# A change to a kernel

A Trainium2 kernel in raw Bass. Each change is traced through the code before it is run; then its result is given, and at the end why.

## The inputs

From the reference program:

~~~python
kernel_name = 'mk_adj_ffn_d2_adj_r2_8a4814'
~~~

The reference program's inputs, by name, type and shape:

~~~text
x: float32 [128, 128, 128]
adj: int32 [128, 128, 128]
L0_gnn_Wq: float32 [128, 128]
L0_gnn_Wk: float32 [128, 128]
L0_gnn_Wv: float32 [128, 128]
L0_gnn_ln1_w: float32 [128]
L0_gnn_ln1_b: float32 [128]
L0_gnn_W1: float32 [128, 128]
L0_gnn_b1: float32 [128]
L0_gnn_ln2_w: float32 [128]
L0_gnn_ln2_b: float32 [128]
L0_gnn_W2: float32 [128, 128]
L0_gnn_b2: float32 [128]
L0_gnn_lnf_w: float32 [128]
L0_gnn_lnf_b: float32 [128]
L0_ffn_W1: float32 [128, 512]
L0_ffn_b1: float32 [512]
L0_ffn_Wg: float32 [512, 8]
L0_ffn_bg: float32 [8]
L0_ffn_Wd: float32 [8, 512, 128]
L0_ffn_bd: float32 [8, 128]
L1_gnn_Wq: float32 [128, 128]
L1_gnn_bq: float32 [128]
L1_gnn_Wk: float32 [128, 128]
L1_gnn_bk: float32 [128]
L1_gnn_Wv: float32 [128, 128]
L1_gnn_bv: float32 [128]
L1_gnn_Wo: float32 [128, 128]
L1_gnn_bo: float32 [128]
L1_ffn_gate_w: float32 [128, 8]
L1_ffn_gate_b: float32 [8]
L1_ffn_W1: float32 [8, 128, 256]
L1_ffn_b1: float32 [8, 256]
L1_ffn_W2: float32 [8, 256, 128]
L1_ffn_b2: float32 [8, 128]
~~~

## The kernel

This version passes the check below. Parts that the changes do not touch are left out, as marked.

~~~python
import math
from contextlib import ExitStack
import concourse.bass as bass
from concourse import mybir
F32 = mybir.dt.float32
BF16 = mybir.dt.bfloat16
I32 = mybir.dt.int32
U32 = mybir.dt.uint32
ALU = mybir.AluOpType
ACT = mybir.ActivationFunctionType
AX = mybir.AxisListType
P = 128
TILES = 4
# ... lines 14 to 20 stand in the diff
C = HID // P
HALF = HID // 2
HEADS = 4
DK = P // HEADS
QK_SCALE = 1.0 / math.sqrt(DK + 1e-09)
ROW = P + 4
MEAN, RSTD, G0, G1 = P, P + 1, P + 2, P + 3
CLASSES = {"gnn0": EXPERTS, "gnn1": EXPERTS * EXPERTS}
USED = {"gnn0": EXPERTS, "gnn1": EXPERTS * (EXPERTS - 1) // 2}
WEIGHTS = [
    "L0_gnn_Wq", "L0_gnn_Wk", "L0_gnn_Wv", "L0_gnn_ln1_w", "L0_gnn_ln1_b", "L0_gnn_W1", "L0_gnn_b1",
    "L0_gnn_ln2_w", "L0_gnn_ln2_b", "L0_gnn_W2", "L0_gnn_b2", "L0_gnn_lnf_w", "L0_gnn_lnf_b",
    "L0_ffn_W1", "L0_ffn_b1", "L0_ffn_Wg", "L0_ffn_bg", "L0_ffn_Wd", "L0_ffn_bd",
    "L1_gnn_Wq", "L1_gnn_bq", "L1_gnn_Wk", "L1_gnn_bk", "L1_gnn_Wv", "L1_gnn_bv", "L1_gnn_Wo", "L1_gnn_bo",
    "L1_ffn_gate_w", "L1_ffn_gate_b", "L1_ffn_W1", "L1_ffn_b1", "L1_ffn_W2", "L1_ffn_b2",
]
RANKING = ("rank_all", "base", "rank_own", "rank", "slot")
GATE0 = ("logit", "top", "diff", "index", "class", "inv", "onehot", "recip", "ex", "sum", "weights") + RANKING
# ... lines 39 to 68 stand in the diff
def bf16_parts(value):
    import numpy as np
    parts, rest = [], np.float32(value)
    for _ in range(3):
        part = (rest.view(np.uint32) & np.uint32(0xFFFF0000)).view(np.float32)
# ... lines 74 to 76 left out
def build(nc, x, adj, w, out):
    batches = x.shape[0]
    tokens = batches * P
    groups = batches // TILES
# ... lines 81 to 89 stand in the diff
            return ctx.enter_context(nc.sbuf_tensor(name, shape, dt))
        def lane_sb(name, shape, dt=F32):
            return [sb(f"{name}_{lane}", shape, dt) for lane in LANES]
        def sem(name):
            return ctx.enter_context(nc.semaphore(name))
        class Signal:
            def __init__(self, name, step=1):
                self.sems = [sem(f"{name}_{lane}") for lane in LANES]
                self.events, self.step, self.base, total = EVENTS[name], step, {}, CREDIT
                for phase in PHASES:
                    self.base[phase] = total
                    total += len(self.events.get(phase, ())) * iters[phase]
            def __getitem__(self, lane):
                return self.sems[lane]
            def nth(self, phase, i, event):
                names = self.events[phase]
                return (i * len(names) + (self.base[phase] + names.index(event) + 1)) * self.step
            def before(self, phase, i, event):
                names = self.events[phase]
                return (i * len(names) + (self.base[phase] + names.index(event) + 1 - len(names))) * self.step
            def end(self, phase):
                return (self.base[phase] + len(self.events.get(phase, ())) * iters[phase]) * self.step
# ... lines 112 to 116 left out
        ids_len = {g: CLASSES[g] * tokens + blocks["exp" + g[-1]] * P for g in CLASSES}
        ids = {g: dram(f"ids_{g}", (ids_len[g], 1), I32) for g in CLASSES}
        row_parts = dram("row_parts", (3, 3, P), BF16)
        out_bias = {"exp0": dram("bd_parts", (3, EXPERTS, P), BF16), "exp1": dram("b2_parts", (3, EXPERTS, P), BF16)}
        hid_bias = {"exp0": dram("b1_parts0", (3, C, P), BF16), "exp1": dram("b1_parts1", (3, EXPERTS * 2, P), BF16)}
# ... lines 122 to 124 left out
        adj_g = group(adj.rearrange("b p f -> (b p) f"))
        rows_g = {"gnn0": group(rows1), "gnn1": group(rows3)}
        ident = sb("ident", [P, P])
# ... lines 128 to 134 left out
        ones3 = sb("ones3", [3, P], BF16)
# ... lines 136 to 139 left out
        NB = max(blocks.values())
# ... lines 141 to 160 left out
        f0_w1 = sb("f0_w1", [P, HID])
        gate_w = {"gnn0": sb("f0_wg", [P, C, EXPERTS]), "gnn1": sb("f1_wg", [P, 1, EXPERTS])}
        gate_b = {"gnn0": sb("f0_bg", [1, TILES, EXPERTS]), "gnn1": sb("f1_bg", [1, TILES, EXPERTS])}
        b10 = sb("b10", [3, C, P], BF16)
        base = sb("base", [P, 64])
        cnt_i, cnt_s = sb("cnt_i", [64, 1], I32), sb("cnt_s", [64, 1], I32)
        nblk, ends = sb("nblk", [64, 1]), sb("ends", [64, 1])
        b_w = sb("b_w", [1, NB], I32)
        t_off = {p: sb(f"t_off_{p}", [1, NB], I32) for p in ("exp0", "exp1")}
        t_lo = {p: sb(f"t_lo_{p}", [1, NB], I32) for p in ("exp0", "exp1")}
# ... lines 171 to 178 stand in the diff
        var_eps, rstd_t = lane_sb("var_eps_t", [P, TILES]), lane_sb("rstd_t", [P, TILES])
        z = lane_sb("z", [P, TILES, P])
        zT = lane_sb("zT", [P, W])
        flat_z = [t[:, :, :].rearrange("p t f -> p (t f)") for t in z]
        past = flat_z[0][0:64, 0:NB]
        b_cls, b_off, b_tmp = flat_z[1][0:1, 0:NB], flat_z[2][0:1, 0:NB], flat_z[3][0:1, 0:NB]
        xnT = lane_sb("xnT", [P, W])
        qT, kT = lane_sb("qT", [P, W]), lane_sb("kT", [P, W])
# ... lines 187 to 193 stand in the diff
        hidden = prob
        v = [t[:, 1, :, :] for t in probT]
        th = [t[:, 2, :, :] for t in probT]
        sw = [t[:, 3, :, :] for t in probT]
        den = lane_sb("den", [P, TILES])
# ... lines 199 to 201 left out
        logit, top, ediff, t_half, t_inv = (lane_sb(n, [P, TILES, EXPERTS])
                                            for n in ("logit", "top", "ediff", "t_half", "t_inv"))
# ... lines 204 to 208 left out
        slot, number = lane_sb("slot", [P, TILES], I32), lane_sb("number", [P, TILES], I32)
        onehot = lane_sb("onehot", [P, TILES, 64], BF16)
        ranks = [t[:, 0:2, :].rearrange("p a b -> p (a b)") for t in hn]
        row_in = [[sb(f"row_in_{lane}_{r}", [P, ROW]) for r in ROUNDS] for lane in LANES]
        id_in = [[sb(f"id_in_{lane}_{r}", [P, 1], I32) for r in ROUNDS] for lane in LANES]
# ... lines 214 to 225 stand in the diff
        passed = sem("wait_passed")
        loaded, consts, prep_pe, prep_dve = (sem(n) for n in ("weights_loaded", "consts_ready", "prep_products",
                                                              "prep_vector_steps"))
        parts_out, parts_in, cleared = sem("bias_parts_written"), sem("bias_parts_read"), sem("lists_cleared")
        plan_pe, plan_dve = sem("plan_products"), sem("plan_vector_steps")
# ... lines 231 to 237 stand in the diff
        ve_ready, rstd = Signal("var_eps"), Signal("rstd")
        pooled, vector = Signal("pooled"), Signal("vector")
# ... lines 240 to 262 left out
        ] + [
            (bias_in[:, j, :], vrow(n)) for j, n in enumerate(("L0_gnn_b1", "L0_gnn_b2", "L1_gnn_bo"))
        ]
        LOADED = 16 * len(weight_loads)
# ... lines 267 to 289 stand in the diff
            for dst, src in weight_loads:
                sp.dma_start(dst, src).then_inc(loaded, 16)
            def load(phase, src, i):
                for lane in LANES:
                    sp.wait_ge(normed[lane], normed.before(phase, i, "0"))
                    sp.sem_inc(passed, 1)
                    sp.wait_ge(pooled[lane], pooled.before(phase, i, "kept"))
# ... lines 297 to 304 stand in the diff
                    sp.sem_inc(passed, 1)
                    sp.dma_start(rows_g[phase][i * NL + lane], y_out[lane][:, :, :]).then_inc(stored[lane], 16)
            def gnn(phase, src):
                load(phase, src, 0)
                if iters[phase] > 1:
                    with sp.Fori(1, iters[phase]) as i:
                        load(phase, src, i)
                        store(phase, i - 1)
# ... lines 313 to 373 stand in the diff
            for dst, at, n in ((out_bias["exp0"], V_BD, EXPERTS), (out_bias["exp1"], V_B2, EXPERTS),
                               (hid_bias["exp0"], V_B10, C), (hid_bias["exp1"], V_B11, 2 * EXPERTS)):
                sp.dma_start(dst.rearrange("j e f -> e j f"), vec_parts[at:at + n, :, :]).then_inc(parts_out, 16)
            sp.wait_ge(parts_out, 16 * 5)
            sp.dma_start(b10[:, :, :], hid_bias["exp0"]).then_inc(parts_in, 16)
# ... lines 379 to 391 left out
        def _(pool):
# ... lines 393 to 436 left out
            def gate_steps(phase, i):
                for lane in LANES:
                    rstd_of(phase, lane, i, "gate", eps_tile, y_out[lane][:, :, RSTD], y_out[lane][:, :, RSTD])
                for lane in LANES:
                    pool.wait_ge(vector[lane], vector.nth(phase, i, "slot"))
                    pool.sem_inc(passed, 1)
# ... lines 443 to 445 left out
                for lane in LANES:
                    pool.wait_ge(numbered[lane], numbers(phase, i))
                    pool.tensor_tensor(number[lane][:, :], number[lane][:, :], number_step[:, :], ALU.add)\
                        .then_inc(pooled[lane], 1)
            pool.wait_ge(consts, CONSTS)
            pool.wait_ge(cleared, 16 * N_CLEAR)
            with pool.Fori(0, iters["gnn0"]) as i:
# ... lines 453 to 459 stand in the diff
                        .then_inc(pooled[lane], 1)
                for lane in LANES:
                    pool.wait_ge(pooled[lane], pooled.before("gnn0", i, "y"))
                    pool.wait_ge(x_loaded[lane], x_loaded.nth("gnn0", i, "x"))
                    pool.tensor_tensor(x_res[lane][:, :, :], x_in[lane][:, :, :],
                                       lnf_b[:, :].unsqueeze(1).to_broadcast((P, TILES, P)), ALU.add)\
                        .then_inc(pooled[lane], 1)
                for k in ("1", "2", "3"):
                    for lane in LANES:
                        rstd_of("gnn0", lane, i, k, eps_tile if k == "3" else eps4_tile)
                for lane in LANES:
                    pool.wait_ge(normed[lane], normed.nth("gnn0", i, "3"))
                    pool.tensor_tensor(hn[lane][:, :, :], z[lane][:, :, :],
                                       lnf_w[:, :].unsqueeze(1).to_broadcast((P, TILES, P)), ALU.mult)\
                        .then_inc(pooled[lane], 1)
                    pool.wait_ge(pooled[lane], pooled.nth("gnn0", i, "scaled"))
                    pool.wait_ge(stored[lane], stored.before("gnn0", i, "y"))
                    pool.tensor_tensor(y_out[lane][:, :, 0:P], hn[lane][:, :, :], x_res[lane][:, :, :], ALU.add)\
                        .then_inc(pooled[lane], 1)
# ... lines 479 to 486 stand in the diff
                                        bounds_check=tokens - 1, oob_is_err=False).then_inc(gathered[lane], 16)
            def put_back(phase, i, r, lane):
                pool.wait_ge(vector[lane], vector.nth(phase, i, f"out{r}"))
                pool.sem_inc(passed, 1)
                pool.indirect_dma_start({"exp0": x2, "exp1": out_rows}[phase],
# ... lines 492 to 515 stand in the diff
            for lane in LANES:
                fixed(pool.iota(number[lane][:, :], [[P, TILES]], base=lane * W, channel_multiplier=1))
            pool.wait_ge(consts, CONSTS + NL)
            with pool.Fori(0, iters["gnn1"]) as i:
# ... lines 520 to 526 stand in the diff
                        .then_inc(pooled[lane], 1)
                    pool.wait_ge(pooled[lane], pooled.nth("gnn1", i, "mask"))
                    pool.tensor_tensor(no_edge1[lane][:, :, :], no_edge[lane][:, :, :],
                                       off_diag[:, :].unsqueeze(1).to_broadcast((P, TILES, P)), ALU.mult)\
                        .then_inc(pooled[lane], 1)
                for lane in LANES:
                    pool.wait_ge(vector[lane], vector.before("gnn1", i, "y"))
                    pool.wait_ge(x_loaded[lane], x_loaded.nth("gnn1", i, "x"))
                    pool.sem_inc(passed, 1)
                    pool.tensor_copy(x_res[lane][:, :, :], x_in[lane][:, :, :]).then_inc(pooled[lane], 1)
                gate_steps("gnn1", i)
# ... lines 538 to 544 stand in the diff
            pe.wait_ge(loaded, LOADED)
            b0, b1, b2, b3 = bank[0][0], bank[0][1], bank[1][0], bank[1][1]
            pe.transpose(b0[:, 0:NCOL], rows[:, :], ident[0:NCOL, 0:NCOL])
            pe.matmul(b1[:, 0:P], wq0[:, :], wk0[:, :], start=True, stop=True)
            pe.transpose(b2[:, 0:P], wv0[:, :], ident[:, :])
            pe.transpose(b2[:, P:2 * P], w10[:, :], ident[:, :])
            pe.transpose(b2[:, 2 * P:3 * P], w20[:, :], ident[:, :]).then_inc(prep_pe, 1)
# ... lines 552 to 596 left out
            def plan(phase):
                n, nb = CLASSES[phase], blocks["exp" + phase[-1]]
                at = 0 if phase == "gnn0" else PLAN_STEPS["gnn0"]
# ... lines 600 to 607 left out
            with pe.Fori(0, iters["gnn0"]) as i:
# ... lines 609 to 646 left out
                for c in range(C):
                    for lane in LANES:
                        if c == 0:
                            pe.wait_ge(copied[lane], copied.nth("gnn0", i, "gate"))
                        if c >= 2:
                            pe.wait_ge(activated[lane], activated.nth("gnn0", i, f"hid{c - 2}"))
                        pe.matmul(bank[lane][1 - c % 2][:, :], f0_w1[:, c * P:(c + 1) * P], xnT[lane][:, :],
                                  start=True, stop=True).then_inc(product[lane], 1)
                for lane in LANES:
                    pe.wait_ge(activated[lane], activated.nth("gnn0", i, f"hid{C - 1}"))
                    logits("gnn0", i, lane, lambda c, t: hidden[lane][:, c, t, :], C)
                for lane in LANES:
# ... lines 659 to 697 stand in the diff
            with pe.Fori(0, iters["gnn1"]) as i:
                for lane in LANES:
                    pe.wait_ge(vector[lane], vector.before("gnn1", i, "base"))
                    turn("gnn1", i, lane, "0", "xn")
                for lane in LANES:
                    pe.wait_ge(copied[lane], copied.nth("gnn1", i, "xn"))
# ... lines 704 to 739 left out
                for lane in LANES:
                    pe.wait_ge(copied[lane], copied.nth("gnn1", i, "prob3"))
                    for t in range(TILES):
                        to = bank[lane][t // 2][:, 0:2 * HEADS * (DK + 1)].rearrange("p (t h d) -> p t h d", t=2, h=HEADS)
# ... lines 744 to 766 left out
        def _(act):
            act.wait_ge(consts, CONSTS)
            for g in CLASSES:
                flat = ids[g].rearrange("(p n) a -> p (n a)", p=P)
                for at in range(0, flat.shape[1], 260):
                    to = min(at + 260, flat.shape[1])
# ... lines 773 to 782 left out
            with act.Fori(0, iters["gnn0"]) as i:
# ... lines 784 to 788 left out
                for lane in LANES:
                    act.wait_ge(vector[lane], vector.nth("gnn0", i, "max"))
                    for t in range(TILES):
                        last = act.activation(prob[lane][:, 0, t, :], bank[lane][1][:, t * P:(t + 1) * P], ACT.Exp,
                                              bias=far[lane][:, 0, t:t + 1], accum_out=den[lane][:, t:t + 1])
# ... lines 794 to 801 left out
                for lane in LANES:
                    act.wait_ge(product[lane], product.nth("gnn0", i, "h1"))
                    act.activation(th[lane], tiles_of(bank[lane][1]), ACT.Tanh, scale=0.5).then_inc(activated[lane], 1)
                for lane in LANES:
                    copy_turned("gnn0", i, lane, "z2", zT[lane])
                for lane in LANES:
                    copy_turned("gnn0", i, lane, "gate", xnT[lane])
                for c in range(C):
                    for lane in LANES:
                        act.wait_ge(product[lane], product.nth("gnn0", i, f"hid{c}"))
                        act.activation(hidden[lane][:, c, :, :], tiles_of(bank[lane][1 - c % 2]), ACT.Gelu,
# ... lines 813 to 824 stand in the diff
            act.preload_act_table(ACT.Exp)
            with act.Fori(0, iters["gnn1"]) as i:
                for lane in LANES:
                    copy_turned("gnn1", i, lane, "xn", xnT[lane])
                for lane in LANES:
                    act.wait_ge(product[lane], product.nth("gnn1", i, "q"))
                    act.activation(qT[lane][:, :], bank[lane][1][:, :], ACT.Identity, bias=bq_s[:, :], scale=QK_SCALE)\
                        .then_inc(activated[lane], 1)
                    act.wait_ge(product[lane], product.nth("gnn1", i, "k"))
                    act.activation(kT[lane][:, :], bank[lane][0][:, :], ACT.Identity, bias=cols[:, R_BK:R_BK + 1])\
                        .then_inc(activated[lane], 1)
# ... lines 836 to 853 left out
        def _(dve):
            count = [0]
            def step(ins):
                count[0] += 1
                ins.then_inc(prep_dve, 1)
                dve.wait_ge(prep_dve, count[0])
# ... lines 860 to 903 left out
            def gate(phase, i):
                n = CLASSES[phase]
                two = phase == "gnn1"
# ... lines 907 to 1009 left out
            def plan(phase):
                n, ex = CLASSES[phase], "exp" + phase[-1]
                nb = blocks[ex]
                at = 0 if phase == "gnn0" else 3
                def step(ins):
                    planned[0] += 1
                    ins.then_inc(plan_dve, 1)
                    dve.wait_ge(plan_dve, planned[0])
# ... lines 1018 to 1037 left out
                else:
                    step(dve.tensor_scalar(b_w[:, 0:nb], b_cls[:, 0:nb], float(n - 1), None, ALU.min))
                    step(dve.tensor_scalar(t_lo[ex][:, 0:nb], b_w[:, 0:nb], 3, None, ALU.arith_shift_right))
                    step(dve.tensor_scalar(t_hi[:, 0:nb], b_w[:, 0:nb], EXPERTS - 1, None, ALU.bitwise_and))
                assert planned[0] == sum(PLAN_STEPS[g] for g in ("gnn0", "gnn1")[:1 + (phase == "gnn1")])
            def exp(phase):
                def z_block(i, r):
                    for lane in LANES:
# ... lines 1046 to 1079 stand in the diff
                return y_out[lane][:, t, 0:P]
            def in_row(lane):
                return y_out[lane][:, :, MEAN:RSTD + 1]
            dve.wait_ge(consts, CONSTS)
            with dve.Fori(0, iters["gnn0"]) as i:
                norm("gnn0", i, "0", lambda lane, t: x_in[lane][:, t, :], loaded_x("gnn0", i))
                for lane in LANES:
                    dve.wait_ge(product[lane], product.nth("gnn0", i, "v"))
                    dve.tensor_copy(v[lane], tiles_of(bank[lane][1])).then_inc(vector[lane], 1)
# ... lines 1089 to 1170 left out
PLAN_STEPS = {"gnn0": 12, "gnn1": 13}
# ... lines 1172 to 1185 left out
~~~

## The check

Each version is built for the chip and then run in the instruction-level simulator with its race detector on. The run must end, and the outputs must be finite and agree with the reference within bounds. A version can fail by a data race, a semaphore race, a deadlock, NaN or inf, wrong values, a read of memory that it has not written, or a refusal by the build. The simulator fills memory that was never written with NaN and refuses most reads of bytes that still belong to an earlier tile.

## Change 1, to the kernel above

~~~diff
--- before.py
+++ after.py
@@ -14,7 +14,8 @@
 W = TILES * P
 NL = 4
 LANES = range(NL)
-ROUNDS = (0, 1)
+NR = 3
+ROUNDS = range(NR)
 EPS = 1e-5
 EXPERTS = 8
 HID = 512
@@ -39,30 +40,32 @@
 GATE1 = ("logit", "top", "diff", "index", "idx", "inv", "pair", "class", "onehot", "recip", "ex", "sum", "p0", "p1",
          "pdiff", "swap", "weights") + RANKING
 EVENTS = {
-    "x_loaded": dict(gnn0=("x",), exp0=("ids0", "ids1"), gnn1=("x",), exp1=("ids0", "ids1")),
-    "w_loaded": dict(gnn0=("adj",), exp0=("w0", "w1"), gnn1=("adj",), exp1=("w0", "w1")),
+    "x_loaded": dict(gnn0=("x",), exp0=("ids0", "ids1", "ids2"), gnn1=("x",), exp1=("ids0", "ids1", "ids2")),
+    "adj_loaded": dict(gnn0=("adj",), gnn1=("adj",)),
     "stored": dict(gnn0=("y",), gnn1=("y",)),
-    "transposed": dict(gnn0=("xn", "prob", "z1", "z2", "gate"), exp0=("z0", "z1"),
-                       gnn1=("xn", "prob0", "prob1", "prob2", "prob3", "o", "gate"), exp1=("z0", "z1")),
-    "copied": dict(gnn0=("xn", "prob", "z1", "z2", "gate"), gnn1=("xn", "prob0", "prob1", "prob2", "prob3", "o", "gate")),
+    "transposed": dict(gnn0=("xn", "prob", "z1", "z2", "gate"), exp0=("z0", "z1", "z2"),
+                       gnn1=("xn", "prob0", "prob1", "prob2", "prob3", "o", "gate"), exp1=("z0", "z1", "z2")),
+    "copied": dict(gnn0=("xn", "prob", "z1", "z2", "gate"), exp0=("z0", "z1", "z2"),
+                   gnn1=("xn", "prob0", "prob1", "prob2", "prob3", "o", "gate"), exp1=("z0", "z1", "z2")),
     "product": dict(gnn0=("qk", "v", "scores", "mixed", "h1", "h2", "hid0", "hid1", "hid2", "hid3", "logits", "ranks"),
-                    exp0=("hid0", "y0", "hid1", "y1"),
+                    exp0=("hid0", "y0", "hid1", "y1", "hid2", "y2"),
                     gnn1=("q", "k", "v", "scores0", "scores1", "scores2", "scores3", "mixed", "h", "logits", "ranks"),
-                    exp1=("hid0", "y0", "hid1", "y1")),
+                    exp1=("hid0", "y0", "hid1", "y1", "hid2", "y2")),
     "activated": dict(gnn0=("qk", "prob", "th0", "th1", "hid0", "hid1", "hid2", "hid3", "gate"),
-                      exp0=("hid0", "hid1"),
-                      gnn1=("q", "k", "prob0", "prob1", "prob2", "prob3", "gate"), exp1=("hid0", "hid1")),
+                      exp0=("hid0", "hid1", "hid2"),
+                      gnn1=("q", "k", "prob0", "prob1", "prob2", "prob3", "gate"), exp1=("up0", "hid0", "up1", "hid1", "up2", "hid2")),
     "stats": dict(gnn0=("0", "1", "2", "3", "gate"), gnn1=("0", "gate")),
     "mean_var": dict(gnn0=("0", "1", "2", "3", "gate"), gnn1=("0", "gate")),
     "var_eps": dict(gnn0=("0", "1", "2", "3", "gate"), gnn1=("0", "gate")),
     "rstd": dict(gnn0=("0", "1", "2", "3", "gate"), gnn1=("0", "gate")),
-    "normed": dict(gnn0=("0", "1", "2", "3", "gate"), gnn1=("0", "gate")),
+    "normed": dict(gnn0=("0", "1", "2", "3", "gate"), exp0=("z0", "z1", "z2"), gnn1=("0", "gate"),
+                   exp1=("z0", "z1", "z2")),
     "pooled": dict(gnn0=("mask", "kept", "scaled", "y", "numbered"), gnn1=("mask", "mask_self", "kept", "numbered")),
     "vector": dict(gnn0=("v", "max", "rden", "hn", "sw0", "sw1") + GATE0,
-                   exp0=("z0", "zT0", "z1", "out0", "zT1", "out1"),
+                   exp0=("out0", "out1", "out2"),
                    gnn1=("v", "max0", "shift0", "max1", "shift1", "max2", "shift2", "max3", "shift3", "rden", "hn", "y")
                    + GATE1,
-                   exp1=("z0", "zT0", "z1", "part0", "out0", "zT1", "part1", "out1")),
+                   exp1=("part0", "out0", "part1", "out1", "part2", "out2")),
 }
 PHASES = ("gnn0", "exp0", "gnn1", "exp1")
 CREDIT = 32
@@ -81,9 +84,9 @@
     blocks = {}
     for phase, gate in (("exp0", "gnn0"), ("exp1", "gnn1")):
         need = tokens // P + USED[gate] - 1
-        blocks[phase] = -(-need // (2 * NL)) * 2 * NL
+        blocks[phase] = -(-need // (NR * NL)) * NR * NL
     iters = {"gnn0": groups // NL, "gnn1": groups // NL,
-             "exp0": blocks["exp0"] // (2 * NL), "exp1": blocks["exp1"] // (2 * NL)}
+             "exp0": blocks["exp0"] // (NR * NL), "exp1": blocks["exp1"] // (NR * NL)}
     ctx = ExitStack()
     with ctx:
         def sb(name, shape, dt=F32):
@@ -171,8 +174,9 @@
         t_hi = sb("t_hi", [1, NB], I32)
         x_in = lane_sb("x_in", [P, TILES, P])
         adj_in = lane_sb("adj_in", [P, TILES, P], I32)
-        no_edge = lane_sb("no_edge", [P, TILES, P], BF16)
-        no_edge1 = lane_sb("no_edge1", [P, TILES, P], BF16)
+        no_edge_all, no_edge1_all = (sb(n, [P, NL * TILES, P], BF16) for n in ("no_edge", "no_edge1"))
+        no_edge, no_edge1 = ([t[:, lane * TILES:(lane + 1) * TILES, :] for lane in LANES]
+                             for t in (no_edge_all, no_edge1_all))
         x_res = lane_sb("x_res", [P, TILES, P])
         bn = lane_sb("bn", [P, TILES, 6])
         mv = lane_sb("mv", [P, TILES, 2])
@@ -187,7 +191,8 @@
         v_one = lane_sb("v_one", [P, TILES, HEADS, DK + 1])
         far = lane_sb("far", [P, HEADS, TILES])
         prob = lane_sb("prob", [P, HEADS, TILES, P])
-        probT = lane_sb("probT", [P, HEADS, TILES, P])
+        probT_all = sb("probT", [P, NL, HEADS, TILES, P])
+        probT = [probT_all[:, lane, :, :, :] for lane in LANES]
         bias_in, bias_row, bias_rest = (prob[0][0:1, h, 0:3, :] for h in range(3))
         bias_rest2 = prob[0][0:1, 3, 0:3, :]
         vec, vec_rest, vec_rest2 = (prob[1][0:NV, h, 0, :] for h in range(3))
@@ -214,12 +219,16 @@
         zb = [[z[lane][:, r, :] for r in ROUNDS] for lane in LANES]
         zbT = [[zT[lane][:, r * P:(r + 1) * P] for r in ROUNDS] for lane in LANES]
         yb = [[y_out[lane][:, r, 0:P] for r in ROUNDS] for lane in LANES]
-        w_up = [probT[lane][:, 0, :, :].rearrange("p t f -> p (t f)") for lane in LANES]
-        w_down = [probT[lane][:, 1, :, :] for lane in LANES]
+        half_all = probT_all[:, 0:2, :, :, :].rearrange("p l h t f -> p (l h t) f")
+        w_down0 = half_all
+        w_down1 = half_all[:, 0:2 * EXPERTS, :]
+        w_up_all = half_all[:, 2 * EXPERTS:4 * EXPERTS, :].rearrange("p (e c) f -> p e (c f)", e=EXPERTS)
+        w_up = [[probT_all[:, 2 + r, lane, :, :].rearrange("p t f -> p (t f)") for r in range(2)] + [qT[lane][:, :]]
+                for lane in LANES]
         hb = [[prob[lane][:, r, :, :] for r in ROUNDS] for lane in LANES]
-        part = [[prob[lane][:, 2 + r, 0, :] for r in ROUNDS] for lane in LANES]
-        up_b = lane_sb("up_b", [3, C, P], BF16)
-        down_b = lane_sb("down_b", [3, 2, P], BF16)
+        part = [[prob[lane][:, NR, r, :] for r in ROUNDS] for lane in LANES]
+        up_b = no_edge_all[0:3, 0:2 * EXPERTS, :]
+        down_b = no_edge1_all[0:3, 0:EXPERTS, :]
         bank = [[ctx.enter_context(nc.psum_tensor(f"bank{lane}_{b}", [P, W], F32)) for b in range(2)] for lane in LANES]
         def tiles_of(t):
             return t[:, :].rearrange("p (t f) -> p t f", t=TILES)
@@ -231,7 +240,7 @@
         gathered = [sem(f"rows_gathered_{lane}") for lane in LANES]
         scattered = [sem(f"rows_scattered_{lane}") for lane in LANES]
         numbered = [sem(f"ids_scattered_{lane}") for lane in LANES]
-        x_loaded, w_loaded = Signal("x_loaded", 16), Signal("w_loaded", 16 * 8)
+        x_loaded, adj_loaded = Signal("x_loaded", 16), Signal("adj_loaded", 16)
         stored = Signal("stored", 16)
         transposed, copied, product, activated = (Signal(n) for n in ("transposed", "copied", "product", "activated"))
         stats, mean_var, normed = Signal("stats"), Signal("mean_var"), Signal("normed")
@@ -267,23 +276,32 @@
         N_CLEAR = sum(-(-n // P // 260) for n in ids_len.values())
         def enter(eng, phase):
             last = PHASES[PHASES.index(phase) - 1]
-            for signal in (x_loaded, w_loaded, stored, product, copied, activated, vector, pooled):
+            for signal in (x_loaded, adj_loaded, stored, product, copied, activated, vector, pooled):
                 for lane in LANES:
                     eng.wait_ge(signal[lane], signal.end(last))
             for lane in LANES:
                 if last.startswith("gnn"):
                     eng.wait_ge(numbered[lane], numbers(last, iters[last] - 1))
                 else:
-                    eng.wait_ge(scattered[lane], scatters(last, iters[last] - 1, 1))
+                    eng.wait_ge(scattered[lane], scatters(last, iters[last] - 1, NR - 1))
         def numbers(phase, i):
             return (i + (0 if phase == "gnn0" else iters["gnn0"]) + 1) * TILES * 16
         def gathers(phase, i, r):
-            return (i * 2 + (2 * iters["exp0"] if phase == "exp1" else 0) + r + 1) * 16
+            return (i * NR + (NR * iters["exp0"] if phase == "exp1" else 0) + r + 1) * 16
         scatters = gathers
+        def later(phase, i, r, k):
+            j, rr = i + (r + k) // NR, (r + k) % NR
+            return [] if isinstance(i, int) and not 0 <= j < iters[phase] else [(j, rr)]
+        def rounds(phase, eng, step):
+            with eng.Fori(0, iters[phase] - 1) as i:
+                for r in ROUNDS:
+                    step(i, r)
+            for r in ROUNDS:
+                step(iters[phase] - 1, r)
         block = ctx.enter_context(nc.Block())
         @block.sync
         def _(sp):
-            for signal in (x_loaded, w_loaded, stored, transposed, copied, product, activated, stats, mean_var,
+            for signal in (x_loaded, adj_loaded, stored, transposed, copied, product, activated, stats, mean_var,
                            ve_ready, rstd, normed, pooled, vector):
                 for lane in LANES:
                     sp.sem_inc(signal[lane], CREDIT * signal.step)
@@ -297,8 +315,7 @@
                     sp.dma_start(x_in[lane][:, :, :], src[i * NL + lane]).then_inc(x_loaded[lane], 16)
                     sp.wait_ge(pooled[lane], pooled.before(phase, i, "mask"))
                     sp.sem_inc(passed, 1)
-                    sp.dma_start(adj_in[lane][:, :, :], adj_g[i * NL + lane]).then_inc(w_loaded[lane], 16)
-                    sp.sem_inc(w_loaded[lane], w_loaded.step - 16)
+                    sp.dma_start(adj_in[lane][:, :, :], adj_g[i * NL + lane]).then_inc(adj_loaded[lane], 16)
             def store(phase, i):
                 for lane in LANES:
                     sp.wait_ge(vector[lane], vector.nth(phase, i, "weights"))
@@ -313,61 +330,31 @@
                 store(phase, iters[phase] - 1)
             gate_of = {"exp0": "gnn0", "exp1": "gnn1"}
             def number_load(phase, i, r, lane):
-                at = sp.value_load(t_off[phase][0:1, bass.ds(i * 2 * NL + (r * NL + lane), 1)], min_val=0,
-                                   max_val=CLASSES[gate_of[phase]] * tokens + (USED[gate_of[phase]] + 2 * NL) * P)
-                sp.wait_ge(vector[lane], vector.before(phase, i, f"out{r}"))
-                sp.sem_inc(passed, 1)
-                if r:
-                    sp.wait_ge(x_loaded[lane], x_loaded.nth(phase, i, "ids0"))
+                at = sp.value_load(t_off[phase][0:1, bass.ds(i * NR * NL + (r * NL + lane), 1)], min_val=0,
+                                   max_val=ids_len[gate_of[phase]] - P)
+                if not isinstance(i, int) or i or r:
+                    (j, q), = later(phase, i, r, -1)
+                    sp.wait_ge(x_loaded[lane], x_loaded.nth(phase, j, f"ids{q}"))
                     sp.sem_inc(passed, 1)
-                if not isinstance(i, int):
+                if not isinstance(i, int) or i:
                     sp.wait_ge(scattered[lane], scatters(phase, i - 1, r))
                     sp.sem_inc(passed, 1)
                 sp.dma_start(id_in[lane][r][:, :], ids[gate_of[phase]][bass.ds(at, P), :]).then_inc(x_loaded[lane], 16)
-            def weight_load(phase, i, r, lane):
-                slot_at = bass.ds(i * 2 * NL + (r * NL + lane), 1)
-                lo = sp.value_load(t_lo[phase][0:1, slot_at], min_val=0, max_val=EXPERTS - 1)
-                if r:
-                    sp.wait_ge(product[lane], product.nth(phase, i, "y0"))
+            def exp(phase):
+                if phase == "exp0":
+                    sp.dma_start(w_down0, w["L0_ffn_Wd"].rearrange("e (c p) f -> p (e c) f", p=P)).then_inc(loaded, 16)
                 else:
-                    sp.wait_ge(product[lane], product.before(phase, i, "y1"))
-                sp.sem_inc(passed, 1)
-                down, up = out_bias[phase], hid_bias[phase]
-                if phase == "exp0":
-                    sp.dma_start(w_down[lane], w["L0_ffn_Wd"][bass.ds(lo, 1), :, :]
-                                 .rearrange("e (c p) f -> p (e c) f", p=P)).then_inc(w_loaded[lane], 16)
-                    sp.dma_start(down_b[lane][:, 0:1, :], down[:, bass.ds(lo, 1), :]).then_inc(w_loaded[lane], 16)
-                    sp.sem_inc(w_loaded[lane], w_loaded.step - 32)
-                else:
-                    hi = sp.value_load(t_hi[0:1, slot_at], min_val=0, max_val=EXPERTS - 1)
-                    up_v = w_up[lane].rearrange("p (k h) -> p k h", k=2)
-                    for k, e in enumerate((lo, hi)):
-                        sp.dma_start(up_v[:, k, :], w["L1_ffn_W1"][bass.ds(e, 1), :, :]
-                                     .rearrange("e d h -> d (e h)")).then_inc(w_loaded[lane], 16)
-                        sp.dma_start(w_down[lane][:, 2 * k:2 * k + 2, :], w["L1_ffn_W2"][bass.ds(e, 1), :, :]
-                                     .rearrange("e (c p) f -> p (e c) f", p=P)).then_inc(w_loaded[lane], 16)
-                        sp.dma_start(up_b[lane][:, 2 * k:2 * k + 2, :], up[:, bass.ds(e * 2, 2), :])\
-                            .then_inc(w_loaded[lane], 16)
-                        sp.dma_start(down_b[lane][:, k:k + 1, :], down[:, bass.ds(e, 1), :]).then_inc(w_loaded[lane], 16)
-            def exp(phase):
-                n = iters[phase]
-                for lane in LANES:
-                    number_load(phase, 0, 0, lane)
-                for lane in LANES:
-                    weight_load(phase, 0, 0, lane)
-                for lane in LANES:
-                    number_load(phase, 0, 1, lane)
-                with sp.Fori(1, n) as i:
-                    for lane in LANES:
-                        weight_load(phase, i - 1, 1, lane)
-                    for lane in LANES:
-                        number_load(phase, i, 0, lane)
-                    for lane in LANES:
-                        weight_load(phase, i, 0, lane)
-                    for lane in LANES:
-                        number_load(phase, i, 1, lane)
-                for lane in LANES:
-                    weight_load(phase, n - 1, 1, lane)
+                    sp.dma_start(w_up_all, w["L1_ffn_W1"].rearrange("e d h -> d e h")).then_inc(loaded, 16)
+                    sp.dma_start(w_down1, w["L1_ffn_W2"].rearrange("e (c p) f -> p (e c) f", p=P)).then_inc(loaded, 16)
+                    sp.dma_start(up_b[:, :, :], hid_bias[phase]).then_inc(loaded, 16)
+                sp.dma_start(down_b[:, :, :], out_bias[phase]).then_inc(loaded, 16)
+                for r in ROUNDS:
+                    for lane in LANES:
+                        number_load(phase, 0, r, lane)
+                with sp.Fori(1, iters[phase]) as i:
+                    for r in ROUNDS:
+                        for lane in LANES:
+                            number_load(phase, i, r, lane)
             sp.wait_ge(prep_dve, PREP_END)
             sp.dma_start(row_parts.rearrange("j b f -> (j b f)").rearrange("(a n) -> a n", a=1),
                          bias_hi[:, :, :, :].rearrange("a j b f -> a (j b f)")).then_inc(parts_out, 16)
@@ -453,7 +440,7 @@
                 for lane in LANES:
                     rstd_of("gnn0", lane, i, "0", eps_tile)
                 for lane in LANES:
-                    pool.wait_ge(w_loaded[lane], w_loaded.nth("gnn0", i, "adj"))
+                    pool.wait_ge(adj_loaded[lane], adj_loaded.nth("gnn0", i, "adj"))
                     pool.wait_ge(product[lane], product.before("gnn0", i, "scores"))
                     pool.sem_inc(passed, 1)
                     pool.tensor_scalar(no_edge[lane][:, :, :], adj_in[lane][:, :, :], 0.0, None, ALU.is_equal)\
@@ -479,8 +466,9 @@
                 gate_steps("gnn0", i)
             def fetch(phase, i, r, lane):
                 pool.wait_ge(x_loaded[lane], x_loaded.nth(phase, i, f"ids{r}"))
-                if r:
-                    pool.wait_ge(gathered[lane], gathers(phase, i, 0))
+                if not isinstance(i, int) or i or r:
+                    (j, q), = later(phase, i, r, -1)
+                    pool.wait_ge(gathered[lane], gathers(phase, j, q))
                 pool.sem_inc(passed, 1)
                 pool.indirect_dma_start(row_in[lane][r][:, :], None, {"exp0": rows1, "exp1": rows3}[phase],
                                         bass.IndirectOffsetOnAxis(id_in[lane][r][:, 0:1], 0),
@@ -492,24 +480,16 @@
                                         bass.IndirectOffsetOnAxis(id_in[lane][r][:, 0:1], 0), yb[lane][r], None,
                                         bounds_check=tokens - 1, oob_is_err=False).then_inc(scattered[lane], 16)
             def exp(phase):
-                n = iters[phase]
-                for lane in LANES:
-                    fetch(phase, 0, 0, lane)
-                with pool.Fori(1, n) as i:
-                    for lane in LANES:
-                        fetch(phase, i - 1, 1, lane)
-                    for lane in LANES:
-                        put_back(phase, i - 1, 0, lane)
-                    for lane in LANES:
-                        fetch(phase, i, 0, lane)
-                    for lane in LANES:
-                        put_back(phase, i - 1, 1, lane)
-                for lane in LANES:
-                    fetch(phase, n - 1, 1, lane)
-                for lane in LANES:
-                    put_back(phase, n - 1, 0, lane)
-                for lane in LANES:
-                    put_back(phase, n - 1, 1, lane)
+                for r in ROUNDS:
+                    for lane in LANES:
+                        fetch(phase, 0, r, lane)
+                def step(i, r):
+                    for lane in LANES:
+                        put_back(phase, i, r, lane)
+                    for j, q in later(phase, i, r, NR):
+                        for lane in LANES:
+                            fetch(phase, j, q, lane)
+                rounds(phase, pool, step)
             enter(pool, "exp0")
             exp("exp0")
             enter(pool, "gnn1")
@@ -520,7 +500,7 @@
                 for lane in LANES:
                     rstd_of("gnn1", lane, i, "0", eps_tile)
                 for lane in LANES:
-                    pool.wait_ge(w_loaded[lane], w_loaded.nth("gnn1", i, "adj"))
+                    pool.wait_ge(adj_loaded[lane], adj_loaded.nth("gnn1", i, "adj"))
                     pool.wait_ge(product[lane], product.before("gnn1", i, "scores3"))
                     pool.sem_inc(passed, 1)
                     pool.tensor_scalar(no_edge[lane][:, :, :], adj_in[lane][:, :, :], 0.0, None, ALU.is_equal)\
@@ -538,7 +518,7 @@
             enter(pool, "exp1")
             exp("exp1")
             for lane in LANES:
-                pool.wait_ge(scattered[lane], scatters("exp1", iters["exp1"] - 1, 1))
+                pool.wait_ge(scattered[lane], scatters("exp1", iters["exp1"] - 1, NR - 1))
         @block.tensor
         def _(pe):
             pe.wait_ge(consts, CONSTS)
@@ -659,39 +639,59 @@
                     rank_products("gnn0", i, lane)
             plan("gnn0")
             def exp(phase):
+                two = phase == "exp1"
+                def chosen(table, i, r, lane):
+                    return pe.value_load(table[0:1, bass.ds(i * NR * NL + (r * NL + lane), 1)], min_val=0,
+                                         max_val=EXPERTS - 1)
+                def row(table, at):
+                    return table[:, bass.ds(at, 1), :].rearrange("p a f -> p (a f)")
+                def z_turn(i, r, lane):
+                    pe.wait_ge(normed[lane], normed.nth(phase, i, f"z{r}"))
+                    for j, q in later(phase, i, r, -2):
+                        pe.wait_ge(vector[lane], vector.nth(phase, j, f"out{q}"))
+                    pe.transpose(bank[lane][0][:, 0:P], zb[lane][r], ident[:, :]).then_inc(transposed[lane], 1)
                 def up(i, r, lane):
-                    pe.wait_ge(vector[lane], vector.nth(phase, i, f"zT{r}"))
-                    pe.wait_ge(w_loaded[lane], w_loaded.nth(phase, i, f"w{r}"))
-                    if r:
-                        pe.wait_ge(vector[lane], vector.nth(phase, i, "out0"))
-                    else:
-                        pe.wait_ge(vector[lane], vector.before(phase, i, "out1"))
-                    weights = f0_w1[:, :] if phase == "exp0" else w_up[lane]
-                    bias = b10 if phase == "exp0" else up_b[lane]
+                    experts = [chosen(t, i, r, lane) for t in (t_lo[phase], t_hi)] if two else []
+                    pe.wait_ge(copied[lane], copied.nth(phase, i, f"z{r}"))
+                    if two:
+                        pe.wait_ge(activated[lane], activated.nth(phase, i, f"up{r}"))
+                    weights = w_up[lane][r] if two else f0_w1[:, :]
                     for c in range(C):
                         to = bank[lane][1][:, c * P:(c + 1) * P]
-                        pe.matmul(to, bias[:, c, :], ones3[:, :], start=True, stop=False)
+                        bias = row(up_b, experts[c // 2] * 2 + c % 2) if two else b10[:, c, :]
+                        pe.matmul(to, bias, ones3[:, :], start=True, stop=False)
                         last = pe.matmul(to, weights[:, c * P:(c + 1) * P], zbT[lane][r], start=False, stop=True)
                     last.then_inc(product[lane], 1)
                 def down(i, r, lane):
+                    experts = [chosen(t, i, r, lane) for t in ((t_lo[phase], t_hi) if two else (t_lo[phase],))]
                     pe.wait_ge(activated[lane], activated.nth(phase, i, f"hid{r}"))
-                    experts = 1 if phase == "exp0" else 2
-                    for k in range(experts):
-                        to = bank[lane][1][:, k * P:(k + 1) * P]
-                        pe.matmul(to, ones3[:, :], down_b[lane][:, k, :], start=True, stop=False)
-                        for c in range(k * C // 2, (k + 1) * C // 2) if experts == 2 else range(C):
-                            last = pe.matmul(to, hb[lane][r][:, c, :], w_down[lane][:, c, :], start=False,
-                                             stop=c == ((k + 1) * C // 2 if experts == 2 else C) - 1)
+                    for j, q in later(phase, i, r, -1):
+                        pe.wait_ge(vector[lane], vector.nth(phase, j, f"out{q}"))
+                    for j, q in later(phase, i, r, 1):
+                        pe.wait_ge(copied[lane], copied.nth(phase, j, f"z{q}"))
+                    n = C // len(experts)
+                    for k, e in enumerate(experts):
+                        to = bank[lane][0][:, (k + 1) * P:(k + 2) * P]
+                        pe.matmul(to, ones3[:, :], row(down_b, e), start=True, stop=False)
+                        for c in range(n):
+                            last = pe.matmul(to, hb[lane][r][:, k * n + c, :],
+                                             row(w_down1 if two else w_down0, e * n + c), start=False, stop=c == n - 1)
                     last.then_inc(product[lane], 1)
-                with pe.Fori(0, iters[phase]) as i:
-                    for r in ROUNDS:
-                        for lane in LANES:
-                            pe.wait_ge(vector[lane], vector.nth(phase, i, f"z{r}"))
-                            pe.transpose(bank[lane][0][:, 0:P], zb[lane][r], ident[:, :]).then_inc(transposed[lane], 1)
-                        for lane in LANES:
-                            up(i, r, lane)
-                        for lane in LANES:
-                            down(i, r, lane)
+                def step(i, r):
+                    for lane in LANES:
+                        down(i, r, lane)
+                    for lane in LANES:
+                        for j, q in later(phase, i, r, 1):
+                            up(j, q, lane)
+                        for j, q in later(phase, i, r, 2):
+                            z_turn(j, q, lane)
+                for lane in LANES:
+                    z_turn(0, 0, lane)
+                pe.wait_ge(loaded, LOADED + 16 * (6 if two else 2))
+                for lane in LANES:
+                    up(0, 0, lane)
+                    z_turn(0, 1, lane)
+                rounds(phase, pe, step)
             enter(pe, "exp0")
             exp("exp0")
             enter(pe, "gnn1")
@@ -813,12 +813,27 @@
                                        bias=cols[:, R_L0B1 + c:R_L0B1 + c + 1]).then_inc(activated[lane], 1)
                 gate_tanh("gnn0", i)
             def exp(phase):
+                def up_copy(i, r, lane):
+                    up_v = w_up[lane][r].rearrange("p (k h) -> p k h", k=2)
+                    for k, table in enumerate((t_lo[phase], t_hi)):
+                        e = act.value_load(table[0:1, bass.ds(i * NR * NL + (r * NL + lane), 1)], min_val=0,
+                                           max_val=EXPERTS - 1)
+                        last = act.activation(up_v[:, k, :], w_up_all[:, bass.ds(e, 1), :].rearrange("p a h -> p (a h)"),
+                                              ACT.Copy)
+                    last.then_inc(activated[lane], 1)
+                def step(i, r):
+                    for lane in LANES:
+                        act.wait_ge(product[lane], product.nth(phase, i, f"hid{r}"))
+                        act.activation(hb[lane][r], tiles_of(bank[lane][1]), ACT.Gelu).then_inc(activated[lane], 1)
+                        if phase == "exp1":
+                            for j, q in later(phase, i, r, 1):
+                                up_copy(j, q, lane)
                 act.preload_act_table(ACT.Gelu)
-                with act.Fori(0, iters[phase]) as i:
-                    for r in ROUNDS:
-                        for lane in LANES:
-                            act.wait_ge(product[lane], product.nth(phase, i, f"hid{r}"))
-                            act.activation(hb[lane][r], tiles_of(bank[lane][1]), ACT.Gelu).then_inc(activated[lane], 1)
+                if phase == "exp1":
+                    act.wait_ge(loaded, LOADED + 16 * 6)
+                    for lane in LANES:
+                        up_copy(0, 0, lane)
+                rounds(phase, act, step)
             enter(act, "exp0")
             exp("exp0")
             enter(act, "gnn1")
@@ -1046,34 +1061,35 @@
                         x_row = row_in[lane][r]
                         dve.wait_ge(gathered[lane], gathers(phase, i, r))
                         dve.tensor_scalar(zb[lane][r], x_row[:, 0:P], x_row[:, MEAN:MEAN + 1], x_row[:, RSTD:RSTD + 1],
-                                          ALU.subtract, ALU.mult).then_inc(vector[lane], 1)
+                                          ALU.subtract, ALU.mult).then_inc(normed[lane], 1)
                 def zT_block(i, r):
                     for lane in LANES:
                         dve.wait_ge(transposed[lane], transposed.nth(phase, i, f"z{r}"))
-                        dve.tensor_copy(zbT[lane][r], bank[lane][0][:, 0:P]).then_inc(vector[lane], 1)
+                        dve.tensor_copy(zbT[lane][r], bank[lane][0][:, 0:P]).then_inc(copied[lane], 1)
                 def out_block(i, r):
-                    for lane in LANES:
-                        x_row, y = row_in[lane][r], bank[lane][1]
+                    two = phase == "exp1"
+                    for lane in LANES:
+                        x_row = row_in[lane][r]
                         dve.wait_ge(product[lane], product.nth(phase, i, f"y{r}"))
-                        if phase == "exp1":
-                            dve.scalar_tensor_tensor(part[lane][r], y[:, 0:P], x_row[:, G0:G0 + 1], x_row[:, 0:P],
-                                                     ALU.mult, ALU.add).then_inc(vector[lane], 1)
-                        else:
-                            dve.scalar_tensor_tensor(yb[lane][r], y[:, 0:P], x_row[:, G0:G0 + 1], x_row[:, 0:P],
-                                                     ALU.mult, ALU.add).then_inc(vector[lane], 1)
-                    if phase == "exp1":
-                        for lane in LANES:
-                            x_row, y = row_in[lane][r], bank[lane][1]
+                        dve.scalar_tensor_tensor((part if two else yb)[lane][r], bank[lane][0][:, P:2 * P],
+                                                 x_row[:, G0:G0 + 1], x_row[:, 0:P], ALU.mult, ALU.add)\
+                            .then_inc(vector[lane], 1)
+                        if two:
                             dve.wait_ge(vector[lane], vector.nth(phase, i, f"part{r}"))
-                            dve.scalar_tensor_tensor(yb[lane][r], y[:, P:2 * P], x_row[:, G1:G1 + 1], part[lane][r],
-                                                     ALU.mult, ALU.add).then_inc(vector[lane], 1)
-                with dve.Fori(0, iters[phase]) as i:
-                    z_block(i, 0)
-                    zT_block(i, 0)
-                    z_block(i, 1)
-                    out_block(i, 0)
-                    zT_block(i, 1)
-                    out_block(i, 1)
+                            dve.scalar_tensor_tensor(yb[lane][r], bank[lane][0][:, 2 * P:3 * P], x_row[:, G1:G1 + 1],
+                                                     part[lane][r], ALU.mult, ALU.add).then_inc(vector[lane], 1)
+                def step(i, r):
+                    out_block(i, r)
+                    for j, q in later(phase, i, r, 2):
+                        zT_block(j, q)
+                    for j, q in later(phase, i, r, NR):
+                        z_block(j, q)
+                z_block(0, 0)
+                z_block(0, 1)
+                zT_block(0, 0)
+                z_block(0, 2)
+                zT_block(0, 1)
+                rounds(phase, dve, step)
             def loaded_x(phase, i):
                 return lambda lane: dve.wait_ge(x_loaded[lane], x_loaded.nth(phase, i, "x"))
             def from_row(lane, t):
~~~

### Trace

1. Hunks in order:
- `ROUNDS = range(NR)` with NR = 3.
- EVENTS: three rounds in the exp phases, `w_loaded` becomes `adj_loaded`, and `copied`/`normed` gain z0..z2.
- `blocks`/`iters` become multiples of 12.
- `no_edge_all`, `no_edge1_all` and `probT_all` are single tensors with lane views.
- `w_down0/1`, `w_up_all`, three `w_up` slots (third `qT`), `up_b` and `down_b` are views of them. `part` moves to head 3.
- `enter`, `gathers`, `later` and `rounds` are changed or new.
- SP: one bulk weight load per phase on `loaded`; `number_load` waits change.
- Pool: three fetches lead.
- PE: pipeline of `down(m)`, `up(m+1)`, `z_turn(m+2)`, with down output moved to bank 0.
- ACT: `up_copy`. DVE: reordered blocks.

2. Shapes. `half_all` is 2·4·4 = 32 rows of 128, and Wd gives 8·4 = 32. `w_down1` is 16 rows (8 experts × 2). `w_up_all` is the other 16, as 8 × 256. `up_b` is [3,16,128], which equals `b1_parts1`. `down_b` is [3,8,128]. The w_up slots 0 and 1 are `probT_all[:, 2 + r, lane]`, lane rows 2 and 3, disjoint from `half_all`. `hb` takes heads 0..2 and `part` head 3, so those are disjoint too. `z`, `zT` and `y_out` hold four tiles, enough for three rounds.

3. Space. Removed: up_b 4·1024 and down_b 4·512, 6144 bytes. Added: a third row_in, 4·528 = 2112, plus small id tiles. Use falls.

4. `loaded` counts. exp0 issues two DMAs (Wd, out_bias), and PE waits `LOADED + 16 * 2`. exp1 issues four more, total 6, and PE and ACT wait `16 * 6`. Both are full totals, so no partial count is met by a wrong DMA. The exp1 loads follow `enter`, whose product end for exp0 follows PE's own wait.

5. Does the bulk load overwrite live probT, v, th, sw, no_edge or qT? `enter` waits the ends of product, copied, activated, vector and pooled. SP's call to it is in left-out lines. In exp0 `down_b` sits in no_edge1; gnn1 pool writes come after `enter(pool, "gnn1")`, which waits for exp0's last product.

6. Who orders PE's and ACT's new reads of `t_lo`/`t_hi`? PE first passes `normed` z0 in `z_turn(0, 0)`, which DVE raises after plan steps that each end in `dve.wait_ge(plan_dve, ...)`. ACT first waits `loaded`, raised by DMAs that SP issues in `exp`. The plan wait SP needs before reading `t_off` is in left-out lines.

7. `later` arithmetic. Symbolic i, r=0, k=-1 gives (i-1, 2). At i=0 the wait is `nth(phase,-1,"out2")`, equal to base, already met. For int 0, `z_turn(0,1)` with k=-2 gives an empty list. In the tail, r=2,k=1 and r=1,k=2 are empty, and k=3 is always empty. `fetch` and `number_load` unpack one pair only when it exists: (0,1) gives (0,0).

8. Event order. PE raises product hid0, y0, hid1, y1, hid2, y2, as listed. ACT in exp1 raises up0, hid0, up1, hid1, up2, hid2, as listed. DVE raises part then out per lane.

9. Bank 0, block m. `down(m)` waits out(m-1) and copied(m+1), so both DVE readers have finished. `z_turn(m+2)` waits out(m), so the down output has been read before the transpose writes. First trip: `z_turn(0,1)` follows `up(0,0)`, which waited copied z0. No PE write meets a DVE read. The Trainium skill's PSUM page says start clears the bits of a whole bank while keeping data; every group here closes before the next start, so no partial sum is lost.

10. Bank 1. `up(m+1)` comes after `down(m)`, which waited hid(m), so ACT has left the bank.

11. SBUF reuse. `up_copy(m+1)` overwrites the slot read by `up(m-2)`, and ACT has passed product hid(m) beforehand. `zbT` for m+2 is written after y(m), later than up(m-1). `hb` for m was last read by down(m-3), ahead of up(m) on PE, whose matmuls complete in program order per the Trainium skill's tensor engine page. `yb` for m: its scatter(m-3) is complete, since ids(m) waited for it.

12. Can `scattered` be met by mixed increments? Put_back(i,0) is followed by fetch(i+1,0), which waits ids0 of i+1, and SP issued that only after `scatters(i, 0)`. So put_back(i,1) starts with the earlier one landed. In the tail three scatters overlap, yet only the final total is awaited. `gathered`: each fetch waits the previous gather. `x_loaded`: each id load waits the previous one.

13. Removed wait in `number_load` on `vector.before(... out r)`. It protected id_in, and `scattered` of the same slot follows vector out, so coverage stays. Row_in is regathered only after `put_back` of that slot waited for out. Weight_load's product waits went with the per-block loads they protected.

14. Deadlock trial, middle m. DVE out(m-1), zT(m+1), z(m+2); PE down(m-1), up(m), z_turn(m+1), down(m), up(m+1), z_turn(m+2). zT(m+1) needs z_turn(m+1), which needs only out(m-1). z(m+2) needs gather m+2, which needs scatter m-1. down(m) needs gelu(m), which needs up(m). No cycle. In the opening, DVE's z(0,2) needs gathers with no output dependence.

15. Bounds. The last block offset is at most n·tokens + (blocks-1)·P, exactly `ids_len - P`. The t_off computation is left out.

16. Is row_in for round 2 initialised, since padding ids are skipped by `oob_is_err=False`? The initialising lines and `CONSTS` are left out; row_in itself is built over ROUNDS. The printed lines show no fault.

17. Values. `experts[c // 2] * 2 + c % 2` matches the hidden bias rows; `e * n + c` matches 4 and 2 rows per expert; columns P and 2P pair with G0 and G1. The ACT Copy of [P,256] is a plain SBUF copy, and the Trainium skill's ScalarE page lists copy in every table set. Here PE takes register offsets for moving operands and for bf16 stationary rows; the Trainium skill does not say how many registers serve them.

18. Weighing: no race, cycle or wrong index was found. The riskiest new access is the bank 0 transpose two blocks ahead, closed by `pe.wait_ge(vector[lane], vector.nth(phase, j, f"out{q}"))` in `z_turn`. Residual risk is a build refusal over registers, or unseen round-2 setup. The forecast is a pass.

Verdict before the run: it passes the check (chance of passing: 77 in 100).

### Result

The version passed the check.

## Why change 1 passed

A near version was refused by the build:

~~~text
AssertionError: ran out of SBUF while allocating tensor up_b (dt.bfloat16[3, 16, 128]); need 4096B, have 4028B (base=225316, top=229344)
  line 1199, in kernel: build(nc, aps["x"], aps["adj"], {n: aps[n] for n in WEIGHTS}, out)
  line 229, in build: up_b = sb("up_b", [3, 2 * EXPERTS, P], BF16)
  line 93, in sb: return ctx.enter_context(nc.sbuf_tensor(name, shape, dt))
~~~

From that version to this one (the hunks that bear on the fault; 7 others are left out):

~~~diff
--- before.py
+++ after.py
@@ -175,6 +175,7 @@
         x_in = lane_sb("x_in", [P, TILES, P])
         adj_in = lane_sb("adj_in", [P, TILES, P], I32)
-        no_edge = lane_sb("no_edge", [P, TILES, P], BF16)
-        no_edge1 = lane_sb("no_edge1", [P, TILES, P], BF16)
+        no_edge_all, no_edge1_all = (sb(n, [P, NL * TILES, P], BF16) for n in ("no_edge", "no_edge1"))
+        no_edge, no_edge1 = ([t[:, lane * TILES:(lane + 1) * TILES, :] for lane in LANES]
+                             for t in (no_edge_all, no_edge1_all))
         x_res = lane_sb("x_res", [P, TILES, P])
         bn = lane_sb("bn", [P, TILES, 6])
@@ -227,6 +228,6 @@
         hb = [[prob[lane][:, r, :, :] for r in ROUNDS] for lane in LANES]
         part = [[prob[lane][:, NR, r, :] for r in ROUNDS] for lane in LANES]
-        up_b = sb("up_b", [3, 2 * EXPERTS, P], BF16)
-        down_b = sb("down_b", [3, EXPERTS, P], BF16)
+        up_b = no_edge_all[0:3, 0:2 * EXPERTS, :]
+        down_b = no_edge1_all[0:3, 0:EXPERTS, :]
         bank = [[ctx.enter_context(nc.psum_tensor(f"bank{lane}_{b}", [P, W], F32)) for b in range(2)] for lane in LANES]
         def tiles_of(t):
~~~

The tightest place is SBUF. The near version kept `up_b` and `down_b` as tensors of their own. The message gives base 225316 and top 229344, so 4028 bytes were left against 4096 for `up_b`. `down_b` would have needed 2048 more, 2116 bytes over in all. The deciding rule, from the message, is that the per-partition total must stay under that top.

This version removes both allocations with `up_b = no_edge_all[0:3, 0:2 * EXPERTS, :]` and `down_b = no_edge1_all[0:3, 0:EXPERTS, :]`. Joining the lane tensors costs nothing: 4 × 1024 bytes is 4096 for each mask, before and after.

The views need disjoint lifetimes. The masks live in the gnn phases and the bias rows in the exp phases. Pool rewrites the masks in gnn1 only after `enter(pool, "gnn1")`, which waits the exp0 ends of `product`, `copied` and `vector`. PE reads the rows only after `pe.wait_ge(loaded, LOADED + 16 * (6 if two else 2))`. SP's own `enter` call is not printed.

The near version stopped at allocation, so none of it was run, and its result says nothing about the 7 hunks left out above. Its message shows only what the two view lines prevent.

The trace in hindsight. The forecast was right. Step 5, with the `loaded` count of step 4, carried the pass, because it checked the aliasing that makes the kernel fit. Step 3 counted 6144 bytes removed and 2112 added correctly, but never noticed how near the limit the kernel stands; the near message supplies that. Step 14 is false where it says `z_turn(m+1)` "needs only out(m-1)": it also waits `normed` z(m+1), which DVE issues one step earlier than out(m-1), so no cycle follows. Step 1 is loose where it calls `iters` a multiple of 12: `blocks` is rounded up to a multiple of NR * NL = 12, and the exp entries of `iters` are that count divided by 12. Steps 5, 6, 15 and 16 rested partly on left-out lines. The pass settles, for the simulator, the doubts over registers and round-2 setup in steps 16 to 18, and says nothing about the chip.

To carry over. When a change adds a buffering round and moves per-block weights into resident tables, compare the new SBUF total with the limit, and for each table made a view of an older buffer check that the phase handover waits for the last reader and that the readers wait for the full load.
